# A change to a kernel

A Trainium2 kernel in Tile for eight cores. Each change is traced through the code before it is run; then its result is given, and at the end why.

## The inputs

From the reference program:

~~~python
kernel_name = 'mk_decoder_postln_d1_seqx_r8_f3acb7'
~~~

The reference program's inputs, by name, type and shape, before any split over the cores:

~~~text
x: bfloat16 [4, 256, 256]
ctx_1024: bfloat16 [4, 256, 128]
L0_attn_Wq: bfloat16 [256, 256]
L0_attn_Wk: bfloat16 [256, 256]
L0_attn_Wv: bfloat16 [256, 256]
L0_attn_Wo: bfloat16 [256, 256]
L0_attn_lambda_q1: bfloat16 [8]
L0_attn_lambda_k1: bfloat16 [8]
L0_attn_lambda_q2: bfloat16 [8]
L0_attn_lambda_k2: bfloat16 [8]
L0_attn_subln_weight: bfloat16 [16]
L0_xattn_Wq: bfloat16 [128, 128]
L0_xattn_bq: bfloat16 [128]
L0_xattn_Wk: bfloat16 [128, 128]
L0_xattn_bk: bfloat16 [128]
L0_ffn_w_gate: bfloat16 [1024, 256]
L0_ffn_w_up: bfloat16 [1024, 256]
L0_ffn_w_down: bfloat16 [256, 1024]
~~~

## The kernel

This version passes the check below.

~~~python
import math
import concourse.bass as bass
import concourse.tile as tile
from concourse import mybir
F32 = mybir.dt.float32
BF = mybir.dt.bfloat16
I32 = mybir.dt.int32
ALU = mybir.AluOpType
ACTF = mybir.ActivationFunctionType
AX = mybir.AxisListType
ENG = mybir.EngineType
LAMBDA_INIT = 0.8 - 0.6 * math.exp(-0.3 * 12)
EPS = 1e-5
NEG = -30000.0
GROUP = [list(range(8))]
def input_shard_spec():
    return {
        "x": (("core_a", "core_b"), None, None),
        "ctx_1024": (("core_a", "core_b"), None, None),
        "L0_ffn_w_gate": (("core_a", "core_b", "hbm"), None),
        "L0_ffn_w_up": (("core_a", "core_b", "hbm"), None),
        "L0_ffn_w_down": (None, ("core_a", "core_b", "hbm")),
    }
def kernel(tc, ins, outs):
    nc = tc.nc
    out = outs[0]
    with (
        tc.tile_pool(name="const", bufs=1) as cp,
        tc.tile_pool(name="work", bufs=1) as wp,
        tc.tile_pool(name="small", bufs=2) as sp,
        tc.tile_pool(name="ps_sc", bufs=2, space=bass.MemoryType.PSUM) as ps_sc,
        tc.tile_pool(name="ps_av", bufs=1, space=bass.MemoryType.PSUM) as ps_av,
        tc.tile_pool(name="ps_ms", bufs=2, space=bass.MemoryType.PSUM) as ps_ms,
        tc.manual_schedule(engines={ENG.PE, ENG.DVE, ENG.Activation, ENG.Pool, ENG.SP}),
    ):
        body(tc, nc, ins, out, cp, wp, sp, ps_sc, ps_av, ps_ms)
def body(tc, nc, ins, out, cp, wp, sp, ps_sc, ps_av, ps_ms):
    V, S, G, PE, SY = nc.vector, nc.scalar, nc.gpsimd, nc.tensor, nc.sync
    def rows(a):
        return a.rearrange("(c p) d -> p c d", p=128)
    def ms(shape, dt=F32):
        return ps_ms.tile(shape, dt, tag="ms", name="ms")
    def sc(shape=(128, 2, 512), dt=F32):
        return ps_sc.tile(list(shape), dt, tag="sc", name="sc")
    PW = ps_av.tile([128, 512], F32, tag="pw", name="pw")
    P0 = ps_av.tile([128, 512], F32, tag="p0", name="p0")
    xin = cp.tile([128, 2, 256], BF, name="xin")
    wk = cp.tile([128, 2, 256], BF, name="wk")
    wq = cp.tile([128, 2, 256], BF, name="wq")
    wv = cp.tile([128, 2, 256], BF, name="wv")
    wo = cp.tile([128, 2, 256], BF, name="wo")
    ctx = cp.tile([128, 2, 128], BF, name="ctx")
    xw = cp.tile([128, 2, 128], BF, name="xw")
    brow = cp.tile([1, 2, 128], BF, name="brow")
    ffl = cp.tile([128, 3, 256], BF, name="ffl")
    lamv = cp.tile([128, 4, 8], BF, name="lamv")
    gcol = cp.tile([128, 1], BF, name="gcol")
    SY.dma_start(out=xin[:], in_=rows(ins["x"][0]))
    S.dma_start(out=wq[:], in_=rows(ins["L0_attn_Wq"][:, :]))
    S.preload_act_table_set("natural_log_exp_and_others")
    SY.dma_start(out=wk[:], in_=rows(ins["L0_attn_Wk"][:, :]))
    SY.dma_start(out=wv[:], in_=rows(ins["L0_attn_Wv"][:, :]))
    SY.dma_start(out=ffl[:, 0, :], in_=ins["L0_ffn_w_gate"][:, :])
    SY.dma_start(out=ffl[:, 1, :], in_=ins["L0_ffn_w_up"][:, :])
    SY.dma_start(out=ffl[:, 2, :].rearrange("p (c h) -> p c h", c=2), in_=rows(ins["L0_ffn_w_down"][:, :]))
    for j, n in enumerate(["lambda_q1", "lambda_k1", "lambda_q2", "lambda_k2"]):
        SY.dma_start(out=lamv[:, j, :], in_=bass.AP(tensor=ins[f"L0_attn_{n}"], offset=0, ap=[[0, 128], [1, 8]]))
    SY.dma_start(out=ctx[:], in_=rows(ins["ctx_1024"][0]))
    SY.dma_start(out=xw[:, 0, :], in_=ins["L0_xattn_Wq"][:, :])
    SY.dma_start(out=xw[:, 1, :], in_=ins["L0_xattn_Wk"][:, :])
    SY.dma_start(out=brow[:, 0, :], in_=ins["L0_xattn_bq"][:].unsqueeze(0))
    SY.dma_start(out=brow[:, 1, :], in_=ins["L0_xattn_bk"][:].unsqueeze(0))
    SY.dma_start(out=wo[:], in_=rows(ins["L0_attn_Wo"][:, :]))
    SY.dma_start(out=gcol[:], in_=bass.AP(tensor=ins["L0_attn_subln_weight"], offset=0, ap=[[0, 8], [1, 16], [1, 1]]))
    wz = cp.tile([128, 384], BF, name="wz")
    I2 = cp.tile([128, 130], BF, name="I2")
    TR = cp.tile([128, 130], BF, name="TR")
    S_own = cp.tile([128, 64], BF, name="S_own")
    nmk = cp.tile([128, 64], BF, name="nmk")
    dm = cp.tile([128, 4], F32, name="dm")
    CM = cp.tile([128, 2, 256], BF, name="CM")
    ON = cp.tile([128, 128], BF, name="ON")
    one_row = cp.tile([1, 256], BF, name="one_row")
    ip = cp.tile([128, 4], I32, name="ip")
    ik = cp.tile([128, 4], I32, name="ik")
    E0 = [wp.tile([128, 16, 128], BF, name=f"E0_{c}") for c in range(2)]
    E1 = [wp.tile([128, 16, 128], BF, name=f"E1_{c}") for c in range(2)]
    va = wp.tile([128, 2, 16, 17], BF, name="va")
    eps_h = cp.tile([128, 1], F32, name="eps_h")
    eps_2 = cp.tile([128, 1], F32, name="eps_2")
    eps_3 = cp.tile([128, 1], F32, name="eps_3")
    V.memset(wz[:], 0.0)
    V.memset(eps_h[:], 16.0 * EPS)
    V.memset(eps_2[:], EPS * EPS)
    V.memset(eps_3[:], EPS)
    pid = G.partition_id()
    par = pid % 2
    G.iota(ip[:], pattern=[[0, 4]], base=0, channel_multiplier=1)
    G.iota(ik[:], pattern=[[1, 4]], base=0, channel_multiplier=0)
    G.memset(I2[:], 1.0)
    G.affine_select(out=I2[:], in_=I2[:], pattern=[[1, 130]], compare_op=ALU.is_equal, fill=0.0, base=0, channel_multiplier=-1)
    G.tensor_copy(out=S_own[:], in_=I2[:, bass.ds(par, 64, step=2)])
    G.memset(TR[:], 0.0)
    G.affine_select(out=TR[:], in_=TR[:], pattern=[[1, 130]], compare_op=ALU.is_ge, fill=NEG, base=0, channel_multiplier=-1)
    G.tensor_copy(out=nmk[:], in_=TR[:, bass.ds(par, 64, step=2)])
    G.memset(va[:, :, :, 16:17], 1.0)
    G.memset(CM[:], -1.0 / 256.0)
    for c in range(2):
        G.tensor_tensor(out=CM[:, c, c * 128:(c + 1) * 128], in0=CM[:, c, c * 128:(c + 1) * 128], in1=I2[:, 0:128], op=ALU.add)
    V.memset(E1[0][:, :, 0:64], 0.0)
    V.memset(E1[1][:, :, 0:64], 0.0)
    V.memset(ON[:], 1.0 / 256.0)
    V.memset(one_row[:], 1.0)
    ident = I2[:, 0:128]
    V.tensor_scalar(out=ip[:], in0=ip[:], scalar1=3, scalar2=3, op0=ALU.arith_shift_right, op1=ALU.bitwise_and)
    V.tensor_tensor(out=dm[:], in0=ip[:], in1=ik[:], op=ALU.is_equal)
    V.tensor_scalar(out=dm[:], in0=dm[:], scalar1=8 ** -0.5, scalar2=None, op0=ALU.mult)
    def warm(n, first=False):
        for _ in range(n):
            PE.matmul(PW[:, 256:512], lhsT=wz[:, 0:128], rhs=wz[:, 128:384], start=first, stop=True, skip_group_check=True)
    xT = wp.tile([128, 2, 256], BF, name="xT")
    xoT = wp.tile([128, 2, 128], BF, name="xoT")
    wT = {n: wp.tile([128, 2, 256], BF, name=f"w{n}T") for n in "qkvo"}
    kT = wp.tile([128, 2, 256], BF, name="kT")
    qx = wp.tile([128, 2, 4, 128], BF, name="qx")
    warm(9, True)
    p = sc((128, 2, 256), BF)
    for c in range(2):
        for d in range(2):
            PE.transpose(p[:, d, c * 128:(c + 1) * 128], xin[:, c, d * 128:(d + 1) * 128], ident)
    V.tensor_copy(out=xT[:], in_=p[:])
    p = ms([128, 2, 128])
    for d in range(2):
        for c in range(2):
            PE.matmul(p[:, d, c * 64:(c + 1) * 64], lhsT=xin[:, c, d * 128:(d + 1) * 128], rhs=S_own[:], start=True, stop=True)
    S.copy(out=xoT[:], in_=p[:])
    def wtr(n, src, e, ps, copy):
        for d in range(2):
            PE.transpose(ps[:, d, :], src[:, e, d * 128:(d + 1) * 128], ident)
        copy(out=wT[n][:, :, e * 128:(e + 1) * 128], in_=ps[:])
    def qproj(e):
        p = P0[:, 0:128]
        for d in range(2):
            PE.matmul(p, lhsT=wT["q"][:, d, e * 128:(e + 1) * 128], rhs=xoT[:, d, :], start=d == 0, stop=d == 1)
        V.tensor_tensor(
            out=qx[:, e, :, :],
            in0=p.unsqueeze(1).broadcast_to([128, 4, 128]),
            in1=dm[:].unsqueeze(2).broadcast_to([128, 4, 128]),
            op=ALU.mult,
        )
    def kproj(e, copy):
        p = PW[:, 0:256]
        for d in range(2):
            PE.matmul(p, lhsT=wT["k"][:, d, e * 128:(e + 1) * 128], rhs=xT[:, d, :], start=d == 0, stop=d == 1)
        copy(out=kT[:, e, :], in_=p)
    wtr("q", wq, 0, ms([128, 2, 128], BF), V.tensor_copy)
    wtr("k", wk, 0, sc((128, 2, 128), BF), S.copy)
    qproj(0)
    kproj(0, S.copy)
    wtr("q", wq, 1, ms([128, 2, 128], BF), V.tensor_copy)
    wtr("k", wk, 1, ms([128, 2, 128], BF), V.tensor_copy)
    pav = P0[:, 0:408].rearrange("p (u j) -> p u j", j=17)
    pav2 = PW[:, 0:136].rearrange("p (u j) -> p u j", j=17)
    def scores(c, s, h):
        n = 512 if s == 0 else 256
        p = sc()
        for g in range(2):
            r = 32 * (2 * h + g)
            PE.matmul(
                p[:, g, 0:n],
                lhsT=kT[r:r + 32, c, s * 128:(s + 1) * 128],
                rhs=qx[r:r + 32, c, :, (0 if s == 0 else 64):128],
                start=True, stop=False,
            )
        for g in range(2):
            PE.matmul(
                p[:, g, 0:n].rearrange("p (k t) -> p k t", k=4)[:, :, 0:64],
                lhsT=ident, rhs=nmk[:].unsqueeze(1).broadcast_to([128, 4, 64]),
                start=False, stop=True,
            )
        if s == 0:
            S.activation(out=E0[c][:, 8 * h:8 * h + 8, :], in_=p[:].rearrange("p g (k t) -> p (g k) t", k=4), func=ACTF.Exp)
        else:
            S.activation(
                out=E1[c][:, 8 * h:8 * h + 8, 64:128].rearrange("p (g k) t -> p g k t", g=2),
                in_=p[:, :, 0:256].rearrange("p g (k t) -> p g k t", k=4), func=ACTF.Exp)
    def av(c, h):
        last = (c, h) == (1, 1)
        base = (0, 8, 16, 0)[2 * c + h]
        dst = pav2 if last else pav
        for s in range(2):
            for u in range(8 * h, 8 * h + 8):
                PE.matmul(
                    dst[:, base + u - 8 * h, :], lhsT=(E0, E1)[s][c][:, u, :], rhs=va[:, s, 8 * c + u // 2, :],
                    start=(s == 0 and u == 8 * h and base == 0), stop=s == 1, skip_group_check=True)
    ob = wp.tile([128, 16, 16], BF, name="ob")
    onT = wp.tile([128, 2, 128], BF, name="onT")
    dd = wp.tile([128, 16, 16], BF, name="dd")
    hm = wp.tile([128, 16], F32, name="hm")
    nlam = cp.tile([128, 1], F32, name="nlam")
    def diff(src, h0, nh):
        r = sp.tile([128, 2 * nh], F32, tag=f"rden{h0}", name="rden")
        V.reciprocal(out=r[:], in_=src[:, :, 16])
        on = sp.tile([128, 2 * nh, 16], F32, tag=f"on{h0}", name="on")
        V.tensor_tensor(out=on[:], in0=src[:, :, 0:16], in1=r[:].unsqueeze(2).broadcast_to([128, 2 * nh, 16]), op=ALU.mult)
        o4 = on[:].rearrange("p (h two) j -> p h two j", two=2)
        d = dd[:, h0:h0 + nh, :]
        V.scalar_tensor_tensor(out=d, in0=o4[:, :, 1, :], scalar=nlam[:], in1=o4[:, :, 0, :], op0=ALU.mult, op1=ALU.add)
        sq = sp.tile([128, nh, 16], BF, tag=f"sq{h0}", name="sq")
        V.tensor_tensor(out=sq[:], in0=d, in1=d, op=ALU.mult)
        V.tensor_reduce(out=hm[:, h0:h0 + nh], in_=sq[:], axis=AX.X, op=ALU.add)
    def hnorm(h0, nh):
        m = hm[:, h0:h0 + nh]
        S.activation(out=m, in_=m, func=ACTF.Ln, bias=eps_h[:])
        S.activation(out=m, in_=m, func=ACTF.Exp, scale=-0.5)
        V.tensor_tensor(out=ob[:, h0:h0 + nh, :], in0=dd[:, h0:h0 + nh, :], in1=m.unsqueeze(2).broadcast_to([128, nh, 16]), op=ALU.mult)
    def onT_chunk(c, copy):
        PE.transpose(pT[:, c, :], ob[:, 8 * c:8 * c + 8, :].rearrange("p h j -> p (h j)"), ident)
        copy(out=onT[:, c, :], in_=pT[:, c, :])
    scores(0, 0, 0)
    scores(0, 0, 1)
    lp = cp.tile([128, 2, 8], F32, name="lp")
    ls = cp.tile([128, 2], F32, name="ls")
    G.tensor_tensor(out=lp[:], in0=lamv[:, 0::2, :], in1=lamv[:, 1::2, :], op=ALU.mult)
    for n in (4, 2, 1):
        G.tensor_tensor(out=lp[:, :, 0:n], in0=lp[:, :, 0:n], in1=lp[:, :, n:2 * n], op=ALU.add)
    S.activation(out=ls[:], in_=lp[:, :, 0], func=ACTF.Exp)
    G.tensor_tensor(out=nlam[:], in0=ls[:, 1:2], in1=ls[:, 0:1], op=ALU.subtract)
    G.tensor_scalar(out=nlam[:], in0=nlam[:], scalar1=-LAMBDA_INIT, scalar2=None, op0=ALU.add)
    qproj(1)
    kproj(1, V.tensor_copy)
    scores(0, 1, 0)
    p = ms([128, 2, 256], BF)
    for c in range(2):
        for d in range(2):
            PE.transpose(p[:, d, c * 128:(c + 1) * 128], wv[:, c, d * 128:(d + 1) * 128], ident)
    V.tensor_copy(out=wT["v"][:], in_=p[:])
    scores(0, 1, 1)
    for c in range(2):
        p = ms([128, 256])
        for d in range(2):
            PE.matmul(p[:], lhsT=xT[:, d, c * 128:(c + 1) * 128], rhs=wT["v"][:, d, :], start=d == 0, stop=d == 1)
        V.tensor_copy(out=va[:, c, :, 0:16], in_=p[:].rearrange("p (h j) -> p h j", h=16))
    scores(1, 0, 0)
    mine = wp.tile([128, 768], BF, name="mine")
    wall = wp.tile([128, 8, 768], BF, name="wall")
    p = ms([128, 512], BF)
    for j in range(4):
        PE.transpose(p[:, j * 128:(j + 1) * 128], ffl[:, j // 2, (j % 2) * 128:(j % 2) * 128 + 128], ident)
    V.tensor_copy(out=mine[:, 0:512], in_=p[:])
    p = ms([128, 256])
    for c in range(2):
        PE.matmul(p[:], lhsT=ffl[:, 2, c * 128:(c + 1) * 128], rhs=CM[:, c, :], start=c == 0, stop=c == 1)
    V.tensor_copy(out=mine[:, 512:768], in_=p[:])
    gs = cp.tile([128, 1], F32, name="gs")
    G.tensor_scalar(out=gs[:], in0=gcol[:], scalar1=(1.0 - LAMBDA_INIT) * 4.0, scalar2=None, op0=ALU.mult)
    with tc.collective(replica_groups=GROUP, shared_outs=[wall[:]], sems=1) as cc:
        inc = cc.remote_dma_broadcast_einops(wall[:], mine[:], remote_sem=cc.sems[0], repeat="R p f -> S p R f")
        cc.wait_inc(cc.sems[0], inc, acquire=[wall[:]])
    scores(1, 1, 0)
    cT = wp.tile([128, 2, 256], BF, name="cT")
    p = ms([128, 2, 256], BF)
    for c in range(2):
        PE.transpose(p[:, 0, c * 128:(c + 1) * 128], ctx[:, c, :], ident)
    for j in range(2):
        PE.transpose(p[:, 1, j * 128:(j + 1) * 128], xw[:, j, :], ident)
    V.tensor_copy(out=cT[:], in_=p[:])
    av(0, 0)
    av(0, 1)
    diff(pav[:, 0:16, :], 0, 8)
    scores(1, 0, 1)
    scores(1, 1, 1)
    xqk = wp.tile([128, 2, 256], BF, name="xqk")
    p = ms([128, 2, 256])
    for j in range(2):
        PE.matmul(p[:, j, :], lhsT=brow[:, j, :], rhs=one_row[:], start=True, stop=False)
        PE.matmul(p[:, j, :], lhsT=cT[:, 1, j * 128:(j + 1) * 128], rhs=cT[:, 0, :], start=False, stop=True)
    V.tensor_copy(out=xqk[:], in_=p[:])
    av(1, 0)
    p = ms([128, 2, 256])
    for e in range(2):
        for c in range(2):
            PE.matmul(p[:, e, :], lhsT=wo[:, c, e * 128:(e + 1) * 128], rhs=CM[:, c, :], start=c == 0, stop=c == 1)
    S.activation(out=wT["o"][:], in_=p[:], func=ACTF.Copy, scale=gs[:])
    diff(pav[:, 16:24, :], 8, 4)
    pen = ms([128, 2, 256])
    for c in range(2):
        PE.matmul(pen[:, c, :], lhsT=xqk[:, 0, c * 128:(c + 1) * 128], rhs=xqk[:, 1, :], start=True, stop=True)
    nmx = sp.tile([128, 2], F32, name="nmx")
    V.tensor_reduce(out=nmx[:], in_=pen[:], axis=AX.X, op=ALU.max, negate=True)
    av(1, 1)
    hnorm(0, 12)
    xp = wp.tile([128, 2, 256], BF, name="xp")
    xs = sp.tile([128, 2], F32, name="xs")
    for c in range(2):
        S.activation(out=xp[:, c, :], in_=pen[:, c, :], func=ACTF.Exp, bias=nmx[:, c:c + 1], accum_out=xs[:, c:c + 1])
    pT = sc((128, 2, 128), BF)
    p1 = sc((128, 2, 128))
    for n in range(2):
        for d in range(2):
            PE.matmul(p1[:, n, :], lhsT=CM[:, d, n * 128:(n + 1) * 128], rhs=xoT[:, d, :], start=(n == 0 and d == 0), stop=False, skip_group_check=True)
    onT_chunk(0, S.copy)
    warm(4)
    for n in range(2):
        PE.matmul(p1[:, n, :], lhsT=wT["o"][:, 0, n * 128:(n + 1) * 128], rhs=onT[:, 0, :], start=False, stop=False, skip_group_check=True)
    diff(pav2, 12, 4)
    hnorm(12, 4)
    V.reciprocal(out=xs[:], in_=xs[:])
    CS = wp.tile([128, 2, 256], BF, name="CS")
    for c in range(2):
        V.tensor_scalar(out=CS[:, c, :], in0=CM[:, c, :], scalar1=xs[:, c:c + 1], scalar2=None, op0=ALU.mult)
    warm(4)
    onT_chunk(1, S.copy)
    xaT = wp.tile([128, 2, 256], BF, name="xaT")
    p = ms([128, 2, 256])
    for n in range(2):
        for c in range(2):
            PE.matmul(p[:, n, :], lhsT=xp[:, c, n * 128:(n + 1) * 128], rhs=CS[:, c, :], start=c == 0, stop=c == 1)
    for n in range(2):
        PE.matmul(p1[:, n, :], lhsT=wT["o"][:, 1, n * 128:(n + 1) * 128], rhs=onT[:, 1, :], start=False, stop=n == 1, skip_group_check=True)
    S.copy(out=xaT[:], in_=p[:])
    c1T = wp.tile([128, 2, 128], BF, name="c1T")
    V.tensor_copy(out=c1T[:], in_=p1[:])
    s1 = wp.tile([128, 2, 128], BF, name="s1")
    s2 = wp.tile([128, 2, 128], BF, name="s2")
    S.activation(out=s1[:], in_=p1[:], func=ACTF.Square, scale=EPS ** 0.5)
    warm(2)
    p2 = sc((128, 2, 128))
    for n in range(2):
        PE.matmul(p2[:, n, :], lhsT=ident, rhs=c1T[:, n, :], start=n == 0, stop=False, skip_group_check=True)
    pst = ms([128, 128])
    for d in range(2):
        PE.matmul(pst[:], lhsT=ON[:], rhs=s1[:, d, :], start=d == 0, stop=False)
    for n in range(2):
        for d in range(2):
            PE.matmul(p2[:, n, :], lhsT=xaT[:, d, n * 128:(n + 1) * 128], rhs=c1T[:, d, :], start=False, stop=d == 1, skip_group_check=True)
        S.activation(out=s2[:, n, :], in_=p2[:, n, :], func=ACTF.Square)
    for d in range(2):
        PE.matmul(pst[:], lhsT=ON[:], rhs=s2[:, d, :], start=False, stop=d == 1)
    rs = wp.tile([128, 128], F32, name="rs")
    S.activation(out=rs[:], in_=pst[:], func=ACTF.Ln, bias=eps_2[:])
    S.activation(out=rs[:], in_=rs[:], func=ACTF.Exp, scale=-0.5)
    S.preload_act_table(ACTF.Silu)
    x2T = wp.tile([128, 2, 128], BF, name="x2T")
    V.tensor_tensor(out=x2T[:], in0=p2[:], in1=rs[:].unsqueeze(1).broadcast_to([128, 2, 128]), op=ALU.mult)
    warm(8)
    hT = wp.tile([128, 8, 128], BF, name="hT")
    sg = wp.tile([128, 8, 128], BF, name="sg")
    pd = P0[:, 0:256]
    for q in range(4):
        if q == 2:
            pgu = [ms([128, 2, 128])[:], ms([128, 2, 128])[:]]
        else:
            t = sc()
            pgu = [t[:, w, 0:256].rearrange("p (r t) -> p r t", r=2) for w in range(2)]
        for w in range(2):
            for r in range(2):
                for d in range(2):
                    PE.matmul(
                        pgu[w][:, r, :],
                        lhsT=wall[:, 2 * q + r, w * 256 + d * 128:w * 256 + (d + 1) * 128],
                        rhs=x2T[:, d, :], start=(d == 0 and r == 0), stop=(d == 1 and r == 1), skip_group_check=True)
        if q == 0:
            for d in range(2):
                PE.matmul(pd, lhsT=x2T[:, d, :], rhs=CM[:, d, :], start=d == 0, stop=False, skip_group_check=True)
        S.activation(out=sg[:, 2 * q:2 * q + 2, :], in_=pgu[0], func=ACTF.Silu)
        V.tensor_tensor(out=hT[:, 2 * q:2 * q + 2, :], in0=sg[:, 2 * q:2 * q + 2, :], in1=pgu[1], op=ALU.mult)
    S.preload_act_table_set("natural_log_exp_and_others")
    for r in range(8):
        PE.matmul(pd, lhsT=hT[:, r, :], rhs=wall[:, r, 512:768], start=False, stop=r == 7, skip_group_check=True)
    junk = wp.tile([128, 256], BF, name="junk")
    ss3 = sp.tile([128, 1], F32, name="ss3")
    S.activation(out=junk[:], in_=pd, func=ACTF.Square, accum_out=ss3[:])
    S.activation(out=ss3[:], in_=ss3[:], func=ACTF.Ln, scale=1.0 / 256.0, bias=eps_3[:])
    S.activation(out=ss3[:], in_=ss3[:], func=ACTF.Exp, scale=-0.5)
    y = wp.tile([128, 256], BF, name="y")
    V.tensor_scalar(out=y[:], in0=pd, scalar1=ss3[:], scalar2=None, op0=ALU.mult)
    yall = wp.tile([128, 8, 256], BF, name="yall")
    with tc.collective(replica_groups=GROUP, shared_outs=[yall[:]], sems=1) as cc:
        inc = cc.remote_dma_broadcast_einops(yall[:], y[:], remote_sem=cc.sems[0], repeat="R p f -> S p R f")
        cc.wait_inc(cc.sems[0], inc, acquire=[yall[:]])
    SY.dma_start(
        out=out[:, :, :].rearrange("b (i q) d -> i b q d", q=2),
        in_=yall[:].rearrange("p (b q) d -> p b q d", q=2),
    )
~~~

## The check

Each version is built for the chip and then run in the instruction-level simulator with its race detector on. The run must end, and the outputs must be finite and agree with the reference within bounds. A version can fail by a data race, a semaphore race, a deadlock, NaN or inf, wrong values, a read of memory that it has not written, or a refusal by the build. The simulator fills memory that was never written with NaN and refuses most reads of bytes that still belong to an earlier tile. Tile gives a tile its slot at its first write; tiles of one tag take their slots in the order in which the code first writes them, while other ready work may be reordered; a deadlock over slots is found when the kernel is built. The race detector takes semaphore waits and drains, with what follows from them, as order. Queue order serves between TensorE's matmuls and transposes, except in the row-tile case below; on another engine it does not order a compute instruction's write after an earlier compute instruction's read, whatever the distance. It also counts as data races, when nothing orders them, two engines on one PSUM bank and 32-partition quadrant, reads included; two matmuls from different row tiles of one tiling mode into one bank and quadrant; and two Pool instructions in which different Q7 cores both read or both write the same 16 partitions, the cores being counted from each operand's start partition. A wait on an engine's compute instruction covers its earlier compute instructions. Most reads of SBUF or PSUM bytes last written under another tensor's name are refused, padding included.

## Change 1, to the kernel above

~~~diff
--- before.py
+++ after.py
@@ -161,29 +161,24 @@
     wtr("k", wk, 1, ms([128, 2, 128], BF), V.tensor_copy)
     pav = P0[:, 0:408].rearrange("p (u j) -> p u j", j=17)
     pav2 = PW[:, 0:136].rearrange("p (u j) -> p u j", j=17)
-    def scores(c, s, h):
-        n = 512 if s == 0 else 256
+    def scores(c, part):
         p = sc()
-        for g in range(2):
-            r = 32 * (2 * h + g)
-            PE.matmul(
-                p[:, g, 0:n],
-                lhsT=kT[r:r + 32, c, s * 128:(s + 1) * 128],
-                rhs=qx[r:r + 32, c, :, (0 if s == 0 else 64):128],
-                start=True, stop=False,
-            )
-        for g in range(2):
-            PE.matmul(
-                p[:, g, 0:n].rearrange("p (k t) -> p k t", k=4)[:, :, 0:64],
-                lhsT=ident, rhs=nmk[:].unsqueeze(1).broadcast_to([128, 4, 64]),
-                start=False, stop=True,
-            )
-        if s == 0:
-            S.activation(out=E0[c][:, 8 * h:8 * h + 8, :], in_=p[:].rearrange("p g (k t) -> p (g k) t", k=4), func=ACTF.Exp)
+        for b in range(2):
+            for g in ([2 * part + b] if part < 2 else [2 * b, 2 * b + 1]):
+                r = 32 * g
+                s, t0, n = (0, 0, 512) if part < 2 else (1, 64, 256)
+                o = 0 if part < 2 else 256 * (g % 2)
+                PE.matmul(
+                    p[:, b, o:o + n], lhsT=kT[r:r + 32, c, s * 128:(s + 1) * 128], rhs=qx[r:r + 32, c, :, t0:128],
+                    start=o == 0, stop=False, skip_group_check=True)
+        for b in range(2):
+            m, k = (p[:, b, :].rearrange("p (k t) -> p k t", k=4)[:, :, 0:64], 4) if part < 2 else (
+                p[:, b, :].rearrange("p (k t) -> p k t", k=8), 8)
+            PE.matmul(m, lhsT=ident, rhs=nmk[:].unsqueeze(1).broadcast_to([128, k, 64]), start=False, stop=True, skip_group_check=True)
+        if part < 2:
+            S.activation(out=E0[c][:, 8 * part:8 * part + 8, :], in_=p[:].rearrange("p g (k t) -> p (g k) t", k=4), func=ACTF.Exp)
         else:
-            S.activation(
-                out=E1[c][:, 8 * h:8 * h + 8, 64:128].rearrange("p (g k) t -> p g k t", g=2),
-                in_=p[:, :, 0:256].rearrange("p g (k t) -> p g k t", k=4), func=ACTF.Exp)
+            S.activation(out=E1[c][:, :, 64:128], in_=p[:].rearrange("p b (k t) -> p (b k) t", k=8), func=ACTF.Exp)
     def av(c, h):
         last = (c, h) == (1, 1)
         base = (0, 8, 16, 0)[2 * c + h]
@@ -217,8 +212,8 @@
     def onT_chunk(c, copy):
         PE.transpose(pT[:, c, :], ob[:, 8 * c:8 * c + 8, :].rearrange("p h j -> p (h j)"), ident)
         copy(out=onT[:, c, :], in_=pT[:, c, :])
-    scores(0, 0, 0)
-    scores(0, 0, 1)
+    scores(0, 0)
+    scores(0, 1)
     lp = cp.tile([128, 2, 8], F32, name="lp")
     ls = cp.tile([128, 2], F32, name="ls")
     G.tensor_tensor(out=lp[:], in0=lamv[:, 0::2, :], in1=lamv[:, 1::2, :], op=ALU.mult)
@@ -229,25 +224,24 @@
     G.tensor_scalar(out=nlam[:], in0=nlam[:], scalar1=-LAMBDA_INIT, scalar2=None, op0=ALU.add)
     qproj(1)
     kproj(1, V.tensor_copy)
-    scores(0, 1, 0)
     p = ms([128, 2, 256], BF)
     for c in range(2):
         for d in range(2):
             PE.transpose(p[:, d, c * 128:(c + 1) * 128], wv[:, c, d * 128:(d + 1) * 128], ident)
     V.tensor_copy(out=wT["v"][:], in_=p[:])
-    scores(0, 1, 1)
-    for c in range(2):
-        p = ms([128, 256])
-        for d in range(2):
-            PE.matmul(p[:], lhsT=xT[:, d, c * 128:(c + 1) * 128], rhs=wT["v"][:, d, :], start=d == 0, stop=d == 1)
-        V.tensor_copy(out=va[:, c, :, 0:16], in_=p[:].rearrange("p (h j) -> p h j", h=16))
-    scores(1, 0, 0)
+    scores(0, 2)
     mine = wp.tile([128, 768], BF, name="mine")
     wall = wp.tile([128, 8, 768], BF, name="wall")
     p = ms([128, 512], BF)
     for j in range(4):
         PE.transpose(p[:, j * 128:(j + 1) * 128], ffl[:, j // 2, (j % 2) * 128:(j % 2) * 128 + 128], ident)
     V.tensor_copy(out=mine[:, 0:512], in_=p[:])
+    scores(1, 2)
+    for c in range(2):
+        p = ms([128, 256])
+        for d in range(2):
+            PE.matmul(p[:], lhsT=xT[:, d, c * 128:(c + 1) * 128], rhs=wT["v"][:, d, :], start=d == 0, stop=d == 1)
+        V.tensor_copy(out=va[:, c, :, 0:16], in_=p[:].rearrange("p (h j) -> p h j", h=16))
     p = ms([128, 256])
     for c in range(2):
         PE.matmul(p[:], lhsT=ffl[:, 2, c * 128:(c + 1) * 128], rhs=CM[:, c, :], start=c == 0, stop=c == 1)
@@ -257,7 +251,7 @@
     with tc.collective(replica_groups=GROUP, shared_outs=[wall[:]], sems=1) as cc:
         inc = cc.remote_dma_broadcast_einops(wall[:], mine[:], remote_sem=cc.sems[0], repeat="R p f -> S p R f")
         cc.wait_inc(cc.sems[0], inc, acquire=[wall[:]])
-    scores(1, 1, 0)
+    scores(1, 0)
     cT = wp.tile([128, 2, 256], BF, name="cT")
     p = ms([128, 2, 256], BF)
     for c in range(2):
@@ -268,14 +262,14 @@
     av(0, 0)
     av(0, 1)
     diff(pav[:, 0:16, :], 0, 8)
-    scores(1, 0, 1)
-    scores(1, 1, 1)
+    scores(1, 1)
     xqk = wp.tile([128, 2, 256], BF, name="xqk")
     p = ms([128, 2, 256])
     for j in range(2):
         PE.matmul(p[:, j, :], lhsT=brow[:, j, :], rhs=one_row[:], start=True, stop=False)
         PE.matmul(p[:, j, :], lhsT=cT[:, 1, j * 128:(j + 1) * 128], rhs=cT[:, 0, :], start=False, stop=True)
     V.tensor_copy(out=xqk[:], in_=p[:])
+    warm(2)
     av(1, 0)
     p = ms([128, 2, 256])
     for e in range(2):
@@ -316,15 +310,17 @@
     for n in range(2):
         for c in range(2):
             PE.matmul(p[:, n, :], lhsT=xp[:, c, n * 128:(n + 1) * 128], rhs=CS[:, c, :], start=c == 0, stop=c == 1)
+    warm(1)
     for n in range(2):
         PE.matmul(p1[:, n, :], lhsT=wT["o"][:, 1, n * 128:(n + 1) * 128], rhs=onT[:, 1, :], start=False, stop=n == 1, skip_group_check=True)
     S.copy(out=xaT[:], in_=p[:])
     c1T = wp.tile([128, 2, 128], BF, name="c1T")
-    V.tensor_copy(out=c1T[:], in_=p1[:])
+    V.tensor_copy(out=c1T[:, 0, :], in_=p1[:, 0, :])
+    S.copy(out=c1T[:, 1, :], in_=p1[:, 1, :])
     s1 = wp.tile([128, 2, 128], BF, name="s1")
     s2 = wp.tile([128, 2, 128], BF, name="s2")
     S.activation(out=s1[:], in_=p1[:], func=ACTF.Square, scale=EPS ** 0.5)
-    warm(2)
+    warm(3)
     p2 = sc((128, 2, 128))
     for n in range(2):
         PE.matmul(p2[:, n, :], lhsT=ident, rhs=c1T[:, n, :], start=n == 0, stop=False, skip_group_check=True)
@@ -336,6 +332,7 @@
             PE.matmul(p2[:, n, :], lhsT=xaT[:, d, n * 128:(n + 1) * 128], rhs=c1T[:, d, :], start=False, stop=d == 1, skip_group_check=True)
         S.activation(out=s2[:, n, :], in_=p2[:, n, :], func=ACTF.Square)
     for d in range(2):
+        warm(2)
         PE.matmul(pst[:], lhsT=ON[:], rhs=s2[:, d, :], start=False, stop=d == 1)
     rs = wp.tile([128, 128], F32, name="rs")
     S.activation(out=rs[:], in_=pst[:], func=ACTF.Ln, bias=eps_2[:])
@@ -374,7 +371,8 @@
     S.activation(out=ss3[:], in_=ss3[:], func=ACTF.Ln, scale=1.0 / 256.0, bias=eps_3[:])
     S.activation(out=ss3[:], in_=ss3[:], func=ACTF.Exp, scale=-0.5)
     y = wp.tile([128, 256], BF, name="y")
-    V.tensor_scalar(out=y[:], in0=pd, scalar1=ss3[:], scalar2=None, op0=ALU.mult)
+    V.tensor_scalar(out=y[:, 0:128], in0=pd[:, 0:128], scalar1=ss3[:], scalar2=None, op0=ALU.mult)
+    S.activation(out=y[:, 128:256], in_=pd[:, 128:256], func=ACTF.Copy, scale=ss3[:])
     yall = wp.tile([128, 8, 256], BF, name="yall")
     with tc.collective(replica_groups=GROUP, shared_outs=[yall[:]], sems=1) as cc:
         inc = cc.remote_dma_broadcast_einops(yall[:], y[:], remote_sem=cc.sems[0], repeat="R p f -> S p R f")
~~~

### Trace

1. The hunks in order.
   - `scores(c, s, h)` becomes `scores(c, part)`. Parts 0 and 1 keep the `E0` form. Part 2 does all four row groups of `s == 1` in one `sc` tile, 256 columns each, with an eight-fold mask and one Exp into `E1[c][:, :, 64:128]`.
   - The calls are regrouped: (0,0), (0,1), (0,2), (1,2), (1,0), (1,1). The `va` projection moves behind the first `mine` copy and `scores(1, 2)`.
   - `warm(2)` goes before `av(1, 0)`, `warm(1)` after the `xaT` matmuls, `warm(2)` becomes `warm(3)`, and a `warm(2)` goes before each `s2` matmul into `pst`. All write `PW[:, 256:512]`.
   - The `c1T` copy is split between V and S, both reading the bank of `p1`.
   - The `y` product is split between V and S, both reading `pd` in `P0`.

2. Shape of the `sc` tile. `sc()` gives `[128, 2, 512]` F32, 4 KiB per partition, so `p[:, 0, :]` is one 2 KiB bank and `p[:, 1, :]` the next. The tag has two slots: four banks. `ps_av` holds two banks and `ms` two, so the total stays at 8. No pool changes.

3. Parts 0 and 1, run by hand. For part 0, b=0 gives g=0, r=0, s=0, t0=0, n=512, o=0, target `p[:, 0, 0:512]`. b=1 gives g=1, r=32, target `p[:, 1, 0:512]`. For part 1 the groups are g=2 and g=3, r=64 and r=96, again one per bank. `start=o == 0` is True in all four. Each row group has a bank to itself, and the mask then adds to `[:, :, 0:64]` of each four-block view with a full 128-row operand. The Exp writes `E0[c][:, 8 * part:8 * part + 8, :]`, the units the earlier `8 * h` slice covered. These parts are sound.

4. Part 2, run by hand. b=0 gives the list `[0, 1]`.
   - g=0: r=0, s=1, t0=64, n=256, o=0. It writes `p[:, 0, 0:256]` with `start=True`.
   - g=1: r=32, o=256. It writes `p[:, 0, 256:512]` with `start=False`.
   - b=1, g=2: r=64, o=0, writes `p[:, 1, 0:256]`.
   - b=1, g=3: r=96, o=256, writes `p[:, 1, 256:512]`.
   Two matmuls now share each bank, on all 128 output partitions, so on all four quadrants.

5. Is the accumulation state right? The matmul of g=0 clears the written-bits of the whole bank and sets those of columns 0 to 255. The matmul of g=1 has no first flag, finds clear bits at columns 256 to 511 and overwrites. This is the idiom of one first flag per bank with disjoint columns. The mask, `start=False`, then adds over all 512 columns: 8 blocks of 64. In issue order the values are right.

6. Is the unit order right? Bank b, offset `256 * (g % 2)`, inner head k gives block `(g % 2) * 4 + k` of the eight. With `"p b (k t) -> p (b k) t"` the unit is 8b + 4(g%2) + k = 4g + k. The previous code wrote `8 * h` plus `4 * g + k` with the global group 2h + g, the same number. `E1[c][:, :, 0:64]` keeps its zeros. The layout closes.

7. Are the two matmuls into one bank ordered? The lhsT of g=0 is `kT[0:32, ...]`, and that of g=1 is `kT[32:64, ...]`, with the rhs likewise. The operand's start partition picks the row tile, and K=32 puts these in row tiles 0 and 32 of the same 32-row tiling mode. The Trainium skill (PSUM page) states that different row tiles may not access one PSUM bank at the same time and that software must synchronise them. It also reports that two such writes into one bank and quadrant raise a collision, or silently give wrong sums at very small widths.

8. Does anything come between? The inner loop issues g=0 and then g=1 directly, both on TensorE. There is no instruction on another engine between them and no read for one to wait on. Disjoint columns do not help, since the conflict is by bank and quadrant. Tile gives two TensorE instructions within a tensor queue order only, with the dependency it records turned into no wait, and that is enough except across row tiles of one tiling mode in one bank and quadrant. The check also names this pair as a data race and excludes queue order for it.

9. Does in-order completion on TensorE save it? The tensor-engine page says matmuls start and end in program order, but also that tiles of different row groups run concurrently, a few nanoseconds apart for N=512. Here N=256 columns stream from each, so the two overlap. Ending in order does not separate the writes. The same holds for g=2 and g=3, and for the second call, `scores(1, 2)`. This is followed to a failure.

10. How did the earlier code avoid it? `scores(c, s, h)` used `p[:, g, 0:n]`, one bank per row group, and the two values of h took separate `sc` tiles. A slot's reuse waits for the Exp that reads it, and that Exp waits on the matmuls. So no two row tiles met in one bank unordered. The new packing removes exactly that.

11. The moved calls. `scores(1, 2)` needs `kT[:, 1]` and `qx[:, 1]`, written by `qproj(1)` and `kproj(1)` above it. `va` is first read in `av(0, 0)`, after the moved projection. `wT["v"]` is still written before it. Each `ms` tile is read out before the tag comes round again. No cycle over slots appears.

12. The `warm` additions. They read the zeros in `wz` and write `PW[:, 256:512]`, in the bank of `pav2` but outside its columns 0 to 135. The `warm(2)` before `av(1, 0)` precedes the `start=True` of `av(1, 1)`. The later ones, without the first flag, clear no bits. Against V's read of `pav2` in `diff(pav2, 12, 4)` the dependency is between engines in one bank, which Tile serialises. All have K=128, so no row-tile issue arises. Those between `pst` matmuls touch another bank.

13. The split reads. V reads `p1[:, 0, :]` and S reads `p1[:, 1, :]`, one bank, two engines; Tile orders any same-bank pair of two engines within a tensor. The same holds for `pd[:, 0:128]` and `pd[:, 128:256]`. The Copy with `scale=ss3[:]` is a `[128, 1]` F32 pointer operand, legal, and `ss3` is written by S itself before. `y` is fully written by the two halves before the broadcast. Nothing here fails.

14. Weighing. Shapes, banks, values in issue order and slots all close. The one fault is the pair of row tiles 0 and 32 (and 64 and 96) in one bank in part 2. It occurs on every schedule, is met first in `scores(0, 2)`, and precedes any output. The forecast is a data race through a PSUM bank conflict.

Verdict before the run: it fails with a data race (chance of passing: 4 in 100).

### Result

The version failed with a data race.

~~~text
concourse.bass_interp.WorkerRaceCondition: Worker process crashed during simulation: 1 (exit code 1), 2 (exit code 1), 3 (exit code 1), 4 (exit code 1), 5 (exit code 1), 6 (exit code 1), 7 (exit code 1), 8 (exit code 1)
Worker 1 raised bass_rust.PsumBankConflict: PSUM bank conflict (core 0): PE WRITE(sc_281) and the earlier PE WRITE(sc_281) both use PSUM bank 0, partitions 0-31, and nothing orders them: the earlier instruction is PE instruction #92 and engine PE is only synchronized with PE instructions through #66. PSUM collision: two Tensor Engine matmuls from different row tiles (stationary operands at SBUF partitions 0 and 32, tiling mode 32x128) write the same PSUM bank quadrant (partitions 0-127 and 0-127) without ordering. The PE array runs different row tiles of one tiling mode concurrently; on trn2 t [cut]
Prior Instruction I-282 :  PE Matmult wait:S[Activation_88]>=4 out=[dt.float32@sc_281_set:[[1024, 128], [1, 256]]] in=[dt.bfloat16@qx_199_set+64:[[1024, 32], [128, 4], [1, 64]], dt.bfloat16@kT_198_set+128:[[512, 32], [1, 128]]] start_tensor_calc=True stop_tensor_calc=False tile_size=(32, 128) tile_position=(0, 0) ldweights=False  layer=timed_kernel
Current Instruction I-283 :  PE Matmult out=[dt.float32@sc_281_set+256:[[1024, 128], [1, 256]]] in=[dt.bfloat16@qx_199_set+32832:[[1024, 32], [128, 4], [1, 64]], dt.bfloat16@kT_198_set+16512:[[512, 32], [1, 128]]] start_tensor_calc=False stop_tensor_calc=False tile_size=(32, 128) tile_position=(32, 0) ldweights=False  layer=timed_kernel
Prior Instruction Traceback:
File "kernel.py", line 36, in kernel
body(tc, nc, ins, out, cp, wp, sp, ps_sc, ps_av, ps_ms)
File "kernel.py", line 232, in body
scores(0, 2)
File "kernel.py", line 171, in scores
PE.matmul(
~~~

## Trying a fix

Steps 7 and 8 found it: I-282 (PE #92) and I-283 of `scores(0, 2)` write `sc_281` columns 0-255 and 256-511 in bank 0 from tile_position (0, 0) and (32, 0); PE is synchronised only through #66. The message is cut. Each bank needs one row tile.

~~~diff
--- before.py
+++ after.py
@@ -85,5 +85,5 @@
     ik = cp.tile([128, 4], I32, name="ik")
     E0 = [wp.tile([128, 16, 128], BF, name=f"E0_{c}") for c in range(2)]
-    E1 = [wp.tile([128, 16, 128], BF, name=f"E1_{c}") for c in range(2)]
+    E1 = wp.tile([128, 32, 128], BF, name="E1")
     va = wp.tile([128, 2, 16, 17], BF, name="va")
     eps_h = cp.tile([128, 1], F32, name="eps_h")
@@ -108,6 +108,6 @@
     for c in range(2):
         G.tensor_tensor(out=CM[:, c, c * 128:(c + 1) * 128], in0=CM[:, c, c * 128:(c + 1) * 128], in1=I2[:, 0:128], op=ALU.add)
-    V.memset(E1[0][:, :, 0:64], 0.0)
-    V.memset(E1[1][:, :, 0:64], 0.0)
+    V.memset(E1[:, 0:16, 0:64], 0.0)
+    V.memset(E1[:, 16:32, 0:64], 0.0)
     V.memset(ON[:], 1.0 / 256.0)
     V.memset(one_row[:], 1.0)
@@ -165,10 +165,10 @@
         p = sc()
         for b in range(2):
-            for g in ([2 * part + b] if part < 2 else [2 * b, 2 * b + 1]):
-                r = 32 * g
+            for e in ([c] if part < 2 else [0, 1]):
+                r = 32 * (2 * (part if part < 2 else c) + b)
                 s, t0, n = (0, 0, 512) if part < 2 else (1, 64, 256)
-                o = 0 if part < 2 else 256 * (g % 2)
+                o = 0 if part < 2 else 256 * e
                 PE.matmul(
-                    p[:, b, o:o + n], lhsT=kT[r:r + 32, c, s * 128:(s + 1) * 128], rhs=qx[r:r + 32, c, :, t0:128],
+                    p[:, b, o:o + n], lhsT=kT[r:r + 32, e, s * 128:(s + 1) * 128], rhs=qx[r:r + 32, e, :, t0:128],
                     start=o == 0, stop=False, skip_group_check=True)
         for b in range(2):
@@ -179,5 +179,5 @@
             S.activation(out=E0[c][:, 8 * part:8 * part + 8, :], in_=p[:].rearrange("p g (k t) -> p (g k) t", k=4), func=ACTF.Exp)
         else:
-            S.activation(out=E1[c][:, :, 64:128], in_=p[:].rearrange("p b (k t) -> p (b k) t", k=8), func=ACTF.Exp)
+            S.activation(out=E1[:, 16 * c:16 * c + 16, 64:128], in_=p[:].rearrange("p b (k t) -> p (b k) t", k=8), func=ACTF.Exp)
     def av(c, h):
         last = (c, h) == (1, 1)
@@ -187,5 +187,6 @@
             for u in range(8 * h, 8 * h + 8):
                 PE.matmul(
-                    dst[:, base + u - 8 * h, :], lhsT=(E0, E1)[s][c][:, u, :], rhs=va[:, s, 8 * c + u // 2, :],
+                    dst[:, base + u - 8 * h, :], lhsT=E0[c][:, u, :] if s == 0 else E1[:, 8 * (u // 4) + 4 * c + u % 4, :],
+                    rhs=va[:, s, 8 * c + u // 2, :],
                     start=(s == 0 and u == 8 * h and base == 0), stop=s == 1, skip_group_check=True)
     ob = wp.tile([128, 16, 16], BF, name="ob")
~~~

In part 2 the first argument now names the half. Bank b holds row tile 2c+b for both chunks, so each bank sees one row tile and queue order suffices. The Exp writes unit 16c+8b+4e+k, and `av` reads 8(u//4)+4c+u%4, the same number. `E1` keeps its total size, and both calls follow `qproj(1)` and `kproj(1)`. Slot order is unchanged. The remaining risk is a fault hidden behind the first, in the split reads or the added `warm` calls. Chance of passing: 88 in 100.

The patched version passed the check.

The run confirms that with one row group per bank in part 2, the packed tile and its single Exp pass, the split reads and added `warm` calls included, though no run tested those alone; a chip run was not made. It cures the fault. "Each bank needs one row tile" is too strong: a wait between the two would also serve. Given up: `scores(0, 2)` alone no longer completes chunk 0. No other place needs mending.

## Why change 1 failed

The deciding rule, in the message and the PSUM page of the Trainium skill, is that different row tiles of one tiling mode may not write one bank and quadrant unordered. Queue order and disjoint columns do not help. Before the change, `p[:, g, 0:n]` in `scores(c, s, h)` gave each row group its own bank. A chip would be harmed too: the skill reports error 1004 for such writes at four or more columns.

The trace in hindsight. Steps 7 to 9 decided it. Step 10 also holds, and parts 0 and 1 keep one row group per bank, as step 3 shows.

The failing run settles that Tile added no wait for the pair: I-283 has none. The build went through, which bears out step 11 that there is no cycle over slots.

The failing run did not test the rest of steps 11 to 13: the calls after `scores(0, 2)`, the `warm` additions and the split reads. The patched version leaves those lines as the change wrote them and passes, so no second fault was hidden there. The unit order of step 6 belongs to the layout that failed. The patched version numbers `E1` afresh, and its pass bears out that new order.

To carry over. When matmuls that use only some of the array's rows are packed more tightly into PSUM, list for each bank the start partitions of the `lhsT` slices that write it. Two different row tiles of one tiling mode in one bank and quadrant with no wait between them can collide, even at disjoint columns and in queue order.
